# First-chunk ordering of the pooled-score matmuls against the evacuation of the transposed coefficients

A Trainium2 kernel in raw Bass, reviewed for correctness before it was run.

## The reference

~~~python
import numpy as np
import jax
import jax.numpy as jnp
def _softmax(x, axis=-1):
    return jax.nn.softmax(x, axis=axis)
def _gelu(x):
    return jax.nn.gelu(x, approximate=True)
def _silu(x):
    return jax.nn.silu(x)
def _sigmoid(x):
    return jax.nn.sigmoid(x)
def _layernorm(x, axis=-1, eps=1e-05):
    m = jnp.mean(x, axis=axis, keepdims=True)
    v = jnp.var(x, axis=axis, keepdims=True)
    return (x - m) / jnp.sqrt(v + eps)
def _scatter_add(tgt, idx, src, axis=0):
    return tgt.at[idx].add(src)
def _segment_sum(src, seg, n):
    return jax.ops.segment_sum(src, seg, n)
kernel_name = 'mk_dlrm_tower_d1_rec_r8_939ece'
def setup_inputs(seed: int=0):
    np.random.seed(seed)
    _w = jnp.asarray
    def _rec_inputs():
        import jax
        import jax.numpy as jnp
        _tk = jax.random.key(seed)
        dense_ctx = jax.random.normal(jax.random.fold_in(_tk, 190), (512, 16), jnp.float32)
        ids = jnp.stack([jax.random.randint(jax.random.fold_in(_tk, 200 + f), (512,), 0, v, jnp.int32) for f, v in enumerate([1000, 125000, 12500, 125000, 1250, 125000, 12500, 1250, 125000, 1000, 125000, 12500, 1000, 125000, 1250, 1000, 125000, 12500, 1000, 12500, 1000, 1000, 1250, 1000, 1000, 1000])], axis=1)
        tbl_0 = 0.05 * jax.random.normal(jax.random.fold_in(_tk, 500 + 0), (1000, 32), jnp.float32)
        tbl_1 = 0.05 * jax.random.normal(jax.random.fold_in(_tk, 500 + 1), (125000, 32), jnp.float32)
        tbl_2 = 0.05 * jax.random.normal(jax.random.fold_in(_tk, 500 + 2), (12500, 32), jnp.float32)
        tbl_3 = 0.05 * jax.random.normal(jax.random.fold_in(_tk, 500 + 3), (125000, 32), jnp.float32)
        tbl_4 = 0.05 * jax.random.normal(jax.random.fold_in(_tk, 500 + 4), (1250, 32), jnp.float32)
        tbl_5 = 0.05 * jax.random.normal(jax.random.fold_in(_tk, 500 + 5), (125000, 32), jnp.float32)
        tbl_6 = 0.05 * jax.random.normal(jax.random.fold_in(_tk, 500 + 6), (12500, 32), jnp.float32)
        tbl_7 = 0.05 * jax.random.normal(jax.random.fold_in(_tk, 500 + 7), (1250, 32), jnp.float32)
        tbl_8 = 0.05 * jax.random.normal(jax.random.fold_in(_tk, 500 + 8), (125000, 32), jnp.float32)
        tbl_9 = 0.05 * jax.random.normal(jax.random.fold_in(_tk, 500 + 9), (1000, 32), jnp.float32)
        tbl_10 = 0.05 * jax.random.normal(jax.random.fold_in(_tk, 500 + 10), (125000, 32), jnp.float32)
        tbl_11 = 0.05 * jax.random.normal(jax.random.fold_in(_tk, 500 + 11), (12500, 32), jnp.float32)
        tbl_12 = 0.05 * jax.random.normal(jax.random.fold_in(_tk, 500 + 12), (1000, 32), jnp.float32)
        tbl_13 = 0.05 * jax.random.normal(jax.random.fold_in(_tk, 500 + 13), (125000, 32), jnp.float32)
        tbl_14 = 0.05 * jax.random.normal(jax.random.fold_in(_tk, 500 + 14), (1250, 32), jnp.float32)
        tbl_15 = 0.05 * jax.random.normal(jax.random.fold_in(_tk, 500 + 15), (1000, 32), jnp.float32)
        tbl_16 = 0.05 * jax.random.normal(jax.random.fold_in(_tk, 500 + 16), (125000, 32), jnp.float32)
        tbl_17 = 0.05 * jax.random.normal(jax.random.fold_in(_tk, 500 + 17), (12500, 32), jnp.float32)
        tbl_18 = 0.05 * jax.random.normal(jax.random.fold_in(_tk, 500 + 18), (1000, 32), jnp.float32)
        tbl_19 = 0.05 * jax.random.normal(jax.random.fold_in(_tk, 500 + 19), (12500, 32), jnp.float32)
        tbl_20 = 0.05 * jax.random.normal(jax.random.fold_in(_tk, 500 + 20), (1000, 32), jnp.float32)
        tbl_21 = 0.05 * jax.random.normal(jax.random.fold_in(_tk, 500 + 21), (1000, 32), jnp.float32)
        tbl_22 = 0.05 * jax.random.normal(jax.random.fold_in(_tk, 500 + 22), (1250, 32), jnp.float32)
        tbl_23 = 0.05 * jax.random.normal(jax.random.fold_in(_tk, 500 + 23), (1000, 32), jnp.float32)
        tbl_24 = 0.05 * jax.random.normal(jax.random.fold_in(_tk, 500 + 24), (1000, 32), jnp.float32)
        tbl_25 = 0.05 * jax.random.normal(jax.random.fold_in(_tk, 500 + 25), (1000, 32), jnp.float32)
        _rk = jax.random.fold_in(_tk, 7)
        W_top1 = 0.0606339 * jax.random.normal(jax.random.fold_in(_tk, 801), (272, 512), jnp.float32)
        W_top2 = 0.0441942 * jax.random.normal(jax.random.fold_in(_tk, 802), (512, 256), jnp.float32)
        W_top3 = 0.0625 * jax.random.normal(jax.random.fold_in(_tk, 803), (256, 1), jnp.float32)
        b_top1 = jnp.zeros((512,), jnp.float32)
        b_top2 = jnp.zeros((256,), jnp.float32)
        return (dense_ctx, ids, tbl_0, tbl_1, tbl_2, tbl_3, tbl_4, tbl_5, tbl_6, tbl_7, tbl_8, tbl_9, tbl_10, tbl_11, tbl_12, tbl_13, tbl_14, tbl_15, tbl_16, tbl_17, tbl_18, tbl_19, tbl_20, tbl_21, tbl_22, tbl_23, tbl_24, tbl_25, W_top1, b_top1, W_top2, b_top2, W_top3)
    dense_ctx, ids, tbl_0, tbl_1, tbl_2, tbl_3, tbl_4, tbl_5, tbl_6, tbl_7, tbl_8, tbl_9, tbl_10, tbl_11, tbl_12, tbl_13, tbl_14, tbl_15, tbl_16, tbl_17, tbl_18, tbl_19, tbl_20, tbl_21, tbl_22, tbl_23, tbl_24, tbl_25, W_top1, b_top1, W_top2, b_top2, W_top3 = _rec_inputs()
    def _L0_rec_setup():
        import jax, jax.numpy as jnp
        import numpy as np
        M_FIELDS = 26
        H1 = 128
        H2 = 128
        BATCH = 256
        EMB_K = 32
        def _cin_layer(x_prev, x0, W, b):
            return jnp.einsum('bik,bjk,hij->bhk', x_prev, x0, W) + b[None, :, None]
        key = jax.random.key(seed)
        k0, k1, k2, k3, k4 = jax.random.split(key, 5)
        inputs = jax.random.normal(k0, (BATCH, M_FIELDS, EMB_K), dtype=jnp.float32)
        W1 = jax.random.normal(k1, (H1, M_FIELDS, M_FIELDS), dtype=jnp.float32) * 0.05
        b1 = jax.random.normal(k2, (H1,), dtype=jnp.float32) * 0.05
        W2 = jax.random.normal(k3, (H2, H1, M_FIELDS), dtype=jnp.float32) * 0.05
        b2 = jax.random.normal(k4, (H2,), dtype=jnp.float32) * 0.05
        return {'inputs': inputs, 'W1': W1, 'b1': b1, 'W2': W2, 'b2': b2}
    _L0_rec_all = _L0_rec_setup()
    _L0_rec_in = {k: v for k, v in _L0_rec_all.items() if k in ('W1', 'b1', 'W2', 'b2')}
    del _L0_rec_all
    return {'dense_ctx': dense_ctx, 'ids': ids, 'tbl_0': tbl_0, 'tbl_1': tbl_1, 'tbl_2': tbl_2, 'tbl_3': tbl_3, 'tbl_4': tbl_4, 'tbl_5': tbl_5, 'tbl_6': tbl_6, 'tbl_7': tbl_7, 'tbl_8': tbl_8, 'tbl_9': tbl_9, 'tbl_10': tbl_10, 'tbl_11': tbl_11, 'tbl_12': tbl_12, 'tbl_13': tbl_13, 'tbl_14': tbl_14, 'tbl_15': tbl_15, 'tbl_16': tbl_16, 'tbl_17': tbl_17, 'tbl_18': tbl_18, 'tbl_19': tbl_19, 'tbl_20': tbl_20, 'tbl_21': tbl_21, 'tbl_22': tbl_22, 'tbl_23': tbl_23, 'tbl_24': tbl_24, 'tbl_25': tbl_25, 'W_top1': W_top1, 'b_top1': b_top1, 'W_top2': W_top2, 'b_top2': b_top2, 'W_top3': W_top3, 'L0_rec_W1': _L0_rec_in['W1'], 'L0_rec_b1': _L0_rec_in['b1'], 'L0_rec_W2': _L0_rec_in['W2'], 'L0_rec_b2': _L0_rec_in['b2']}
def reference(dense_ctx, ids, tbl_0, tbl_1, tbl_2, tbl_3, tbl_4, tbl_5, tbl_6, tbl_7, tbl_8, tbl_9, tbl_10, tbl_11, tbl_12, tbl_13, tbl_14, tbl_15, tbl_16, tbl_17, tbl_18, tbl_19, tbl_20, tbl_21, tbl_22, tbl_23, tbl_24, tbl_25, W_top1, b_top1, W_top2, b_top2, W_top3, L0_rec_W1, L0_rec_b1, L0_rec_W2, L0_rec_b2):
    import jax
    import jax.numpy as jnp
    def _L0_rec_ref(inputs, W1, b1, W2, b2):
        import jax, jax.numpy as jnp
        import numpy as np
        M_FIELDS = 26
        H1 = 128
        H2 = 128
        BATCH = 256
        EMB_K = 32
        def _cin_layer(x_prev, x0, W, b):
            return jnp.einsum('bik,bjk,hij->bhk', x_prev, x0, W) + b[None, :, None]
        x1 = _cin_layer(inputs, inputs, W1, b1)
        x2 = _cin_layer(x1, inputs, W2, b2)
        res = jnp.concatenate([x1, x2], axis=1)
        return jnp.sum(res, axis=-1)
    e = jnp.stack([tbl_0[ids[:, 0]], tbl_1[ids[:, 1]], tbl_2[ids[:, 2]], tbl_3[ids[:, 3]], tbl_4[ids[:, 4]], tbl_5[ids[:, 5]], tbl_6[ids[:, 6]], tbl_7[ids[:, 7]], tbl_8[ids[:, 8]], tbl_9[ids[:, 9]], tbl_10[ids[:, 10]], tbl_11[ids[:, 11]], tbl_12[ids[:, 12]], tbl_13[ids[:, 13]], tbl_14[ids[:, 14]], tbl_15[ids[:, 15]], tbl_16[ids[:, 16]], tbl_17[ids[:, 17]], tbl_18[ids[:, 18]], tbl_19[ids[:, 19]], tbl_20[ids[:, 20]], tbl_21[ids[:, 21]], tbl_22[ids[:, 22]], tbl_23[ids[:, 23]], tbl_24[ids[:, 24]], tbl_25[ids[:, 25]]], axis=1)
    z = _L0_rec_ref(e, L0_rec_W1, L0_rec_b1, L0_rec_W2, L0_rec_b2)
    z = z.reshape(z.shape[0], -1)
    h = jnp.concatenate([z, dense_ctx], axis=1)
    h = jnp.maximum(h @ W_top1 + b_top1, 0.0)
    h = jnp.maximum(h @ W_top2 + b_top2, 0.0)
    y = h @ W_top3
    return y
_drawn_inputs = setup_inputs
def setup_inputs(seed=0):
    import zlib
    import numpy as np
    out = dict(_drawn_inputs(seed))
    spreads = {'b_top1': (0.0, 0.8), 'b_top2': (0.0, 0.8)}
    factors = {'tbl_0': 8.0,
     'tbl_1': 8.0,
     'tbl_2': 8.0,
     'tbl_3': 8.0,
     'tbl_4': 8.0,
     'tbl_5': 8.0,
     'tbl_6': 8.0,
     'tbl_7': 8.0,
     'tbl_8': 8.0,
     'tbl_9': 8.0,
     'tbl_10': 8.0,
     'tbl_11': 8.0,
     'tbl_12': 8.0,
     'tbl_13': 8.0,
     'tbl_14': 8.0,
     'tbl_15': 8.0,
     'tbl_16': 8.0,
     'tbl_17': 8.0,
     'tbl_18': 8.0,
     'tbl_19': 8.0,
     'tbl_20': 8.0,
     'tbl_21': 7.69,
     'tbl_22': 8.0,
     'tbl_23': 8.0,
     'tbl_24': 8.0,
     'tbl_25': 8.0,
     'L0_rec_W1': 7.893,
     'L0_rec_W2': 3.924,
     'dense_ctx': 5.185}
    for name, (base, spread) in spreads.items():
        noise = np.random.default_rng([zlib.crc32(name.encode()), seed]).standard_normal(out[name].shape)
        drawn = base * np.exp(spread * noise) if base else spread * noise
        out[name] = jnp.asarray(drawn.astype(out[name].dtype))
    for name, factor in factors.items():
        out[name] = (out[name] * factor).astype(out[name].dtype)
    return out
~~~

## The kernel before

This version failed with a data race:

~~~text
PsumBankConflict: PSUM bank conflict (core 0): PE WRITE(bank4) and the earlier Activation READ(bank4) both use PSUM bank 4, partitions 0-31, and nothing orders them: the earlier instruction is Activation instruction #68 and engine PE is only synchronized with Activation instructions through #66. Two engines may not access one 2048-byte PSUM bank within the same 32-partition quadrant at the same time, reads included and whether or not their bytes overlap (here partitions 0-127 on Activation and 0-127 on PE): the bank is one single-ported RAM per partition and the hardware does not arbitrate. On trn2 the NEFF runs to completion and NRT reports TRAINIUM_NC_ERROR_TYPE_PSUM_COLLISION (NRT_EXEC_COMPLETED_WITH_ERR, code 1004), a colliding read can return corrupted data and a colliding Activation or DVE write is mostly dropped; measured for every pairing of a PE write, an Activation read or write and a DVE read or write in one block, clean across quadrants and across banks. Order the two with a semaphore wait, or put them on different banks. (neuron-cc's scheduler fences such pairs, in a pass concourse does not run; Tile serializes the accesses to each PSUM bank.)
Prior Instruction I-723 : ACT Activation wait:S[turned]>=11 out=[dt.float32@v_x_set+512:[[640, 128], [1, 128]]] in=[dt.float32@bank4_set:[[512, 128], [1, 128]], 0, 1, 0] func=ActivationFunctionType.Copy  update:S[turned_out]++1
[cut]
~~~

~~~python
import concourse.bass as bass
from concourse import mybir
from concourse.alu_op_type import AluOpType as ALU
from contextlib import ExitStack
FIELDS, K, BATCH, HID = 26, 32, 512, 128
CHUNK = 128
CHUNKS = BATCH // CHUNK
QUADS = 4
GROUPS = CHUNK // QUADS
STARTS, SIZES = (0, 10, 18), (10, 8, 8)
D, E, F = 0, 1, 2
PARTS = (E, F, D)
ND, NE, NF = SIZES
TRI = [n * (n + 1) // 2 for n in SIZES]
ROWS_AT = (0, TRI[0], TRI[0] + TRI[1])
ONE = sum(TRI)
NY = ONE + 1
NEF = NE * NF
NX = NEF + NE + NF
CY = FIELDS + 1
CX = ND + 1
PCOLS = NY + NX
CROSS = NEF + ND * (NE + NF)
MROWS = CROSS // 2
DEEP = ND // 2
RCOLS = NY + CROSS
WRAP = tuple(n // 2 - 1 for n in SIZES)
EMB_AT = (0, ND + WRAP[0], ND + NE + WRAP[0] + WRAP[1])
EMB_COLS = FIELDS + sum(WRAP)
YB, XB = 4, 8
U1, U2 = 512, 256
def shift_row(part, s):
    n = SIZES[part]
    return ROWS_AT[part] + (s * n if s <= n // 2 else (n - s) * n + s)
def tower_kernel(nc, dense_t, ids, tables, w_top1, b_top1, w_top2, b_top2, w_top3, w1, b1, w2t, b2, out):
    f32, i32 = mybir.dt.float32, mybir.dt.int32
    ACT = mybir.ActivationFunctionType
    assert NY == 128 and NEF == 64 and NE == NF and CROSS == NE * (ND + NF) + NF * ND and ND % 2 == 0
    with ExitStack() as ctx:
        def sb(name, shape, dt=f32):
            return ctx.enter_context(nc.sbuf_tensor(name, shape, dt))
        def sem(name):
            return ctx.enter_context(nc.semaphore(name))
        def view(t, offset, dims, at=0, parts=128):
            row = 1
            for n in t.shape[1:]:
                row *= n
            return bass.AP(t, at * row + offset, [[row, parts]] + [list(d) for d in dims])
        ids_all = sb("ids_all", [128, CHUNKS, FIELDS], i32)
        rows = sb("rows", [128, FIELDS, K])
        emb = sb("emb", [128, GROUPS, EMB_COLS])
        blk = sb("blk", [128, GROUPS, QUADS, CY])
        prod = sb("prod", [128, GROUPS, PCOLS])
        t_y = sb("t_y", [NY, CY, CHUNK])
        t_x = sb("t_x", [128, 1 + DEEP, CHUNK])
        t_f = sb("t_f", [128, ND, CHUNK])
        w1_raw = sb("w1_raw", [128, FIELDS, FIELDS])
        wq = sb("wq", [128, FIELDS, FIELDS])
        w2 = sb("w2", [128, FIELDS, HID])
        wq_y = sb("wq_y", [128, NY])
        wq_cross = sb("wq_cross", [128, 3, CROSS])
        r = sb("r", [128, FIELDS, RCOLS])
        s_x = sb("s_x", [128, ND, NEF])
        v_y = sb("v_y", [NY, FIELDS, HID])
        v_x = sb("v_x", [2 * NEF, DEEP, HID])
        u_y = sb("u_y", [NY, HID])
        u_m = sb("u_m", [MROWS, 2, HID])
        m_x = sb("m_x", [MROWS, 2, CHUNK])
        ident = sb("ident", [128, 128])
        b2_col = sb("b2_col", [128, 1])
        kb2 = sb("kb2", [128, 1])
        z = sb("z", [128, 2, CHUNK])
        dense = sb("dense", [16, BATCH])
        wt1 = sb("wt1", [128, 2, U1])
        wt1d = sb("wt1d", [16, U1])
        bt1 = sb("bt1", [128, U1 // 128])
        wt2 = sb("wt2", [128, U1 // 128, U2])
        bt2 = sb("bt2", [128, U2 // 128])
        wt3 = sb("wt3", [128, U2 // 128])
        h1 = sb("h1", [128, U1 // 128, CHUNK])
        h2 = sb("h2", [128, U2 // 128, CHUNK])
        y = sb("y", [1, BATCH])
        bank = [ctx.enter_context(nc.psum_tensor(f"bank{n}", [128, 512], f32)) for n in range(8)]
        ps_y, ps_x = bank[0:2], bank[2:4]
        ps_z = bank[4:6]
        ps_h1 = (bank[6], bank[7], bank[4], bank[5])
        ps_h2, ps_out = (bank[6], bank[7]), bank[4]
        ids_loaded, w1_loaded, w2_loaded, b1_loaded = sem("ids_loaded"), sem("w1_loaded"), sem("w2_loaded"), sem("b1_loaded")
        mlp_loaded, b2_loaded = sem("mlp_loaded"), sem("b2_loaded")
        rows_in = [sem(f"rows_in{p}") for p in range(3)]
        rows_used = [sem(f"rows_used{p}") for p in range(3)]
        presets = sem("presets")
        ident_ready = sem("ident_ready")
        dve_done = sem("dve_done")
        wq_ready = sem("wq_ready")
        cross_mm, cross_out = sem("cross_mm"), sem("cross_out")
        cross_added = sem("cross_added")
        turned, turned_out = sem("turned"), sem("turned_out")
        kb2_ready = sem("kb2_ready")
        pairs_ready = sem("pairs_ready")
        blk_copied = sem("blk_copied")
        prod_ready = sem("prod_ready")
        y_mm, x_mm = sem("y_mm"), sem("x_mm")
        y_out, x_out = sem("y_out"), sem("x_out")
        z2_mm, z1_mm, z2_out, z1_out = sem("z2_mm"), sem("z1_mm"), sem("z2_out"), sem("z1_out")
        m_moved = sem("m_moved")
        h1_mm, h1_out, h2_mm, h2_out = sem("h1_mm"), sem("h1_out"), sem("h2_mm"), sem("h2_out")
        out_mm, out_out, stored = sem("out_mm"), sem("out_out"), sem("stored")
        NYB, NXB = GROUPS // YB, GROUPS // XB
        TURN_U = [("uy", 0, 1), ("um", 0, 2)]
        TURN_V = [("vy", n, min(4, FIELDS - n)) for n in range(0, FIELDS, 4)] + [("vx", n, min(4, DEEP - n)) for n in range(0, DEEP, 4)]
        U1T, U2T = U1 // 128, U2 // 128
        M_LOADS = (1 + ND) * 16
        CROSS_BANKS = 6
        TURN_BANKS = (6, 7) + (5, 4, 6, 7, 0, 1, 2, 3, 4)
        GATED = 5
        block = ctx.enter_context(nc.Block())
        @block.sync
        def _(sp):
            sp.dma_start(ids_all[:, :, :], ids.rearrange("(c p) f -> p c f", p=CHUNK)).then_inc(ids_loaded, 16)
            sp.dma_start(w1_raw[:, :, :], w1).then_inc(w1_loaded, 16)
            half = FIELDS // 2
            sp.dma_start(w2[:, 0:half, :], w2t[:, 0:half, :]).then_inc(w2_loaded, 16)
            sp.dma_start(w2[:, half:, :], w2t[:, half:, :]).then_inc(w2_loaded, 16)
            sp.dma_start(wt1[:, :, :], w_top1[0:2 * HID, :].rearrange("(t p) n -> p t n", p=128)).then_inc(mlp_loaded, 16)
            sp.dma_start(wt1d[:, :], w_top1[2 * HID:, :]).then_inc(mlp_loaded, 16)
            sp.dma_start(dense[:, :], dense_t).then_inc(mlp_loaded, 16)
            sp.dma_start(wt2[:, :, :], w_top2.rearrange("(t p) n -> p t n", p=128)).then_inc(mlp_loaded, 16)
            sp.dma_start(bt1[:, :], b_top1).then_inc(mlp_loaded, 16)
            sp.dma_start(bt2[:, :], b_top2).then_inc(mlp_loaded, 16)
            sp.dma_start(wt3[:, :], w_top3).then_inc(mlp_loaded, 16)
            def move_m(c, first):
                sp.wait_ge(x_out, NXB * (c + 1))
                if not first:
                    sp.wait_ge(z1_mm, c)
                sp.dma_start(m_x[0:NEF, 0, :], t_x[NEF:2 * NEF, 0, :]).then_inc(m_moved, 16)
                for j in range(ND):
                    n, row = divmod(NEF + j * (NE + NF), MROWS)
                    sp.dma_start(m_x[row:row + NE + NF, n, :], t_f[NEF:NX, j, :]).then_inc(m_moved, 16)
            move_m(0, True)
            with sp.Fori(1, CHUNKS) as c:
                move_m(c, False)
            sp.wait_ge(out_out, CHUNKS)
            sp.dma_start(out, y[:, :]).then_inc(stored, 16)
            sp.wait_ge(stored, 16)
        MLP_LOADS = 7 * 16
        @block.gpsimd
        def _(pool):
            pool.memset(ident[:, :], 0.0).then_inc(ident_ready, 1)
            pool.wait_ge(ident_ready, 1)
            pool.affine_select(out=ident[:, :], in_=ident[:, :], compare_op=ALU.not_equal, fill=1.0, base=0,
                               pattern=[[-1, 128]], channel_multiplier=1).then_inc(ident_ready, 1)
            pool.wait_ge(ids_loaded, 16)
            for c in range(CHUNKS):
                for p in PARTS:
                    if c > 0:
                        pool.wait_ge(rows_used[p], c)
                    for f in range(STARTS[p], STARTS[p] + SIZES[p]):
                        pool.indirect_dma_start(
                            rows[:, f, :], None, tables[f],
                            bass.IndirectOffsetOnAxis(ap=ids_all[:, c, f:f + 1], axis=0)).then_inc(rows_in[p], 16)
        def diagonal(part, s):
            return view(wq, STARTS[part] * (FIELDS + 1) + s, [(FIELDS + 1, SIZES[part] - s)])
        def blk_views(p, q):
            here = slice(32 * q, 32 * q + 32)
            return (blk[here, :, q, 1 + STARTS[p]:1 + STARTS[p] + SIZES[p]],
                    emb[here, :, EMB_AT[p]:EMB_AT[p] + SIZES[p]])
        @block.vector
        def _(dve):
            steps = [0]
            def settle(instruction):
                steps[0] += 1
                instruction.then_inc(dve_done, 1)
                dve.wait_ge(dve_done, steps[0])
            dve.wait_ge(w1_loaded, 16)
            settle(dve.tensor_tensor(wq[:, :, :], w1_raw[:, :, :], w1_raw[:, :, :].rearrange("p a b -> p b a"), ALU.add))
            settle(dve.tensor_copy(view(wq, 0, [(FIELDS + 1, FIELDS)]), view(w1_raw, 0, [(FIELDS + 1, FIELDS)])))
            d0, e0, f0 = STARTS
            for p in range(3):
                for s in range(SIZES[p]):
                    at = shift_row(p, s)
                    dve.tensor_copy(wq_y[:, at:at + SIZES[p] - s], diagonal(p, s))
            def block_of(out_t, offset, a0, na, c0, nc_):
                step = nc_
                if isinstance(offset, tuple):
                    offset, step = offset
                return dve.tensor_copy(view(out_t, offset, [(step, na), (1, nc_)]), wq[:, a0:a0 + na, c0:c0 + nc_])
            block_of(wq_cross, 0, e0, NE, f0, NF)
            block_of(wq_cross, NEF, d0, ND, e0, NE + NF)
            block_of(wq_cross, (CROSS, ND + NF), e0, NE, d0, ND)
            block_of(wq_cross, (CROSS + ND, ND + NF), e0, NE, f0, NF)
            block_of(wq_cross, CROSS + NE * (ND + NF), f0, NF, d0, ND)
            block_of(wq_cross, 2 * CROSS, f0, NF, d0, ND + NE)
            block_of(wq_cross, 2 * CROSS + NF * (ND + NE), e0, NE, d0, ND).then_inc(wq_ready, 1)
            settle(dve.memset(blk[:, :, :, :], 0.0))
            for q in range(QUADS):
                dve.memset(blk[32 * q:32 * q + 32, :, q, 0:1], 1.0)
            dve.memset(prod[:, :, ONE:ONE + 1], 1.0).then_inc(presets, 1)
            def products(c, first):
                for p in PARTS:
                    at, size = STARTS[p], SIZES[p]
                    dve.wait_ge(rows_in[p], 16 * size * (c + 1))
                    col = EMB_AT[p]
                    if not first:
                        dve.wait_ge(blk_copied, 2 * c)
                    dve.transpose(emb[:, :, col + size:col + size + WRAP[p]].rearrange("p g f -> p f g"),
                                  rows[:, at:at + WRAP[p], :])
                    dve.transpose(emb[:, :, col:col + size].rearrange("p g f -> p f g"),
                                  rows[:, at:at + size, :]).then_inc(rows_used[p], 1)
                    dve.wait_ge(rows_used[p], c + 1)
                    if p == PARTS[0] and not first:
                        dve.wait_ge(y_mm, NYB * c)
                    if p == D:
                        for q in range(QUADS):
                            dve.tensor_copy(*blk_views(p, q))
                    n, rows_at, gs = size, ROWS_AT[p], (EMB_COLS, GROUPS)
                    shifts = (n + 1) // 2
                    last = dve.tensor_tensor(view(prod, rows_at, [(PCOLS, GROUPS), (n, shifts), (1, n)]),
                                             view(emb, col, [gs, (0, shifts), (1, n)]),
                                             view(emb, col, [gs, (1, shifts), (1, n)]), ALU.mult)
                    if n % 2 == 0:
                        last = dve.tensor_tensor(prod[:, :, rows_at + n * shifts:rows_at + n * shifts + n // 2],
                                                 emb[:, :, col:col + n // 2], emb[:, :, col + n // 2:col + n], ALU.mult)
                    if p == F:
                        dve.tensor_tensor(view(prod, NY, [(PCOLS, GROUPS), (NF, NE), (1, NF)]),
                                          view(emb, EMB_AT[E], [gs, (1, NE), (0, NF)]),
                                          view(emb, EMB_AT[F], [gs, (0, NE), (1, NF)]), ALU.mult)
                        last = dve.tensor_copy(view(prod, NY + NEF, [(PCOLS, GROUPS), (NE, 2), (1, NE)]),
                                               view(emb, EMB_AT[E], [gs, (EMB_AT[F] - EMB_AT[E], 2), (1, NE)]))
                        last.then_inc(pairs_ready, 1)
                last.then_inc(prod_ready, 1)
            products(0, True)
            dve.wait_ge(cross_out, FIELDS)
            other, single = NY, NY + NEF
            wide = ND + NE
            def add_cross(which):
                for s in range(which, ND):
                    rows_at = shift_row(D, s)
                    dst = view(r, e0 * RCOLS + rows_at, [(1, ND - s), (RCOLS, NE + NF)])
                    src = single + ((s * RCOLS) if which == 0 else s * (NE + NF))
                    dve.tensor_tensor(dst, dst, view(r, src, [(RCOLS + NE + NF, ND - s), (1, NE + NF)]), ALU.add)
                part_row = ROWS_AT[F] - ROWS_AT[E]
                part_src = NE * RCOLS
                for s in range(which, NE):
                    rows_at, n = shift_row(E, s), NE - s
                    src = e0 * RCOLS + other + ((s * RCOLS) if which == 0 else s * wide)
                    dst = view(r, rows_at, [(part_row, 2), (1, n), (RCOLS, ND)])
                    dve.tensor_tensor(dst, dst, view(r, src, [(part_src, 2), (RCOLS + wide, n), (1, ND)]), ALU.add)
                    dst = view(r, f0 * RCOLS + rows_at, [(part_row - part_src, 2), (1, n), (RCOLS, NE)])
                    dve.tensor_tensor(dst, dst, view(r, src + ND, [(part_src, 2), (RCOLS + wide, n), (1, NE)]), ALU.add)
                dst = view(r, NY, [(NF, NE), (1, NF), (RCOLS, ND)])
                tail = NY + NE * wide
                if which == 0:
                    src = view(r, f0 * RCOLS + tail, [(ND, NE), (RCOLS, NF), (1, ND)])
                else:
                    src = view(r, e0 * RCOLS + tail, [(RCOLS, NE), (ND, NF), (1, ND)])
                sum_t = dst if which == 0 else view(s_x, 0, [(NF, NE), (1, NF), (NEF, ND)])
                return dve.tensor_tensor(sum_t, dst, src, ALU.add)
            settle(add_cross(0))
            add_cross(1).then_inc(cross_added, 1)
            with dve.Fori(1, CHUNKS) as c:
                products(c, False)
        @block.scalar
        def _(act):
            act.dma_start(wq_y[:, ONE:ONE + 1], b1).then_inc(b1_loaded, 16)
            act.dma_start(b2_col[:, :], b2).then_inc(b2_loaded, 16)
            act.wait_ge(b2_loaded, 16)
            act.activation(kb2[:, :], b2_col[:, :], ACT.Copy, scale=float(K)).then_inc(kb2_ready, 1)
            act.wait_ge(kb2_ready, 1)
            def turn_out(turns, first):
                for n, (what, c0, m) in enumerate(turns):
                    dst = {"uy": None, "um": u_m, "vx": v_x, "vy": v_y}[what]
                    src = bank[TURN_BANKS[first + n]]
                    act.wait_ge(turned, first + n + 1)
                    if what == "uy":
                        ins = act.activation(u_y[:, :], src[0:NY, 0:HID], ACT.Copy)
                    else:
                        ins = act.activation(dst[:, c0:c0 + m, :].rearrange("p c h -> p (c h)"),
                                             src[0:dst.shape[0], 0:m * HID], ACT.Copy)
                    ins.then_inc(turned_out, 1)
            def blk_copy(c, first):
                for p in (E, F):
                    act.wait_ge(rows_used[p], c + 1)
                    if not first:
                        act.wait_ge(y_mm, NYB * c)
                    for q in range(QUADS):
                        ins = act.activation(*blk_views(p, q), ACT.Copy)
                    ins.then_inc(blk_copied, 1)
            def t_out(c, between=None):
                for n in range(NYB):
                    if between:
                        between(c - 1, n)
                    act.wait_ge(y_mm, NYB * c + n + 1)
                    act.activation(
                        view(t_y, n * YB, [(32, QUADS), (CHUNK, CY), (1, YB)], parts=NY),
                        view(ps_y[n % 2], 0, [(CY, QUADS), (1, CY), (QUADS * CY, YB)], parts=NY),
                        ACT.Copy).then_inc(y_out, 1)
                    if n < NXB:
                        m = n
                        act.wait_ge(x_mm, NXB * c + m + 1)
                        for dst, first_slot, first_col, step, cols, at, src_at, parts in (
                                (t_x, 0, 0, 2, 1 + DEEP, NEF, 0, NEF),
                                (t_x, 1, 1, 2, DEEP, 0, 0, NEF),
                                (t_f, 0, 1, 1, ND, NEF, NEF, NE + NF)):
                            ins = act.activation(
                                view(dst, first_slot * CHUNK + m * XB, [(32, QUADS), (CHUNK, cols), (1, XB)], at, parts),
                                view(ps_x[m % 2], first_col, [(CX, QUADS), (step, cols), (QUADS * CX, XB)], src_at, parts),
                                ACT.Copy)
                        ins.then_inc(x_out, 1)
            def z_out(c, which, mm, done, bias):
                act.wait_ge(mm, c + 1)
                if bias is None:
                    act.activation(z[:, which, :], ps_z[which][:, 0:CHUNK], ACT.Copy).then_inc(done, 1)
                else:
                    act.activation(z[:, which, :], ps_z[which][:, 0:CHUNK], ACT.Identity, bias=bias).then_inc(done, 1)
            def relu(c, tiles, mm, done, dst, src, bias):
                for t in range(tiles):
                    act.wait_ge(mm, tiles * c + t + 1)
                    act.activation(dst[:, t, :], src[t][:, 0:CHUNK], ACT.Relu,
                                   bias=bias[:, t:t + 1]).then_inc(done, 1)
            def out_copy(c):
                act.wait_ge(out_mm, c + 1)
                act.activation(y[0:1, bass.ts(c, CHUNK)], ps_out[0:1, 0:CHUNK], ACT.Copy).then_inc(out_out, 1)
            def perceptron(c, step):
                if step == 0:
                    relu(c, U1T, h1_mm, h1_out, h1, ps_h1, bt1)
                    relu(c, U2T, h2_mm, h2_out, h2, ps_h2, bt2)
                if step == 2:
                    out_copy(c)
            for c in range(FIELDS):
                act.wait_ge(cross_mm, c + 1)
                act.activation(r[:, c, :], bank[c % CROSS_BANKS][:, 0:RCOLS], ACT.Copy).then_inc(cross_out, 1)
                if c == FIELDS - GATED - 1:
                    turn_out(TURN_U, 0)
                    act.wait_ge(presets, 1)
                    blk_copy(0, True)
            t_out(0)
            turn_out(TURN_V, len(TURN_U))
            blk_copy(1, False)
            act.wait_ge(mlp_loaded, MLP_LOADS)
            z_out(0, 0, z1_mm, z1_out, None)
            z_out(0, 1, z2_mm, z2_out, kb2[:, 0:1])
            with act.Fori(1, CHUNKS - 1) as c:
                t_out(c, perceptron)
                blk_copy(c + 1, False)
                z_out(c, 0, z1_mm, z1_out, None)
                z_out(c, 1, z2_mm, z2_out, kb2[:, 0:1])
            t_out(CHUNKS - 1, perceptron)
            z_out(CHUNKS - 1, 0, z1_mm, z1_out, None)
            z_out(CHUNKS - 1, 1, z2_mm, z2_out, kb2[:, 0:1])
            for step in range(NYB):
                perceptron(CHUNKS - 1, step)
        @block.tensor
        def _(pe):
            part_of = [p for p in range(3) for _ in range(SIZES[p])]
            pe.wait_ge(wq_ready, 1)
            pe.wait_ge(w2_loaded, 32)
            pe.wait_ge(b1_loaded, 16)
            busy = {4: (turned_out, 2), 6: (y_out, NYB), 8: (x_out, NXB), 10: (turned_out, 4)}
            def turn(turns, first):
                for n, (what, c0, m) in enumerate(turns):
                    at = first + n
                    if at in busy:
                        pe.wait_ge(*busy[at])
                    ps = bank[TURN_BANKS[at]]
                    for j in range(m):
                        if what == "uy":
                            src = wq_y[:, :]
                        elif what == "um":
                            src = wq_cross[:, D, j * MROWS:(j + 1) * MROWS]
                        elif what == "vy":
                            src = r[:, c0 + j, 0:NY]
                        else:
                            src = view(s_x, 2 * (c0 + j) * NEF, [(1, 2 * NEF)])
                        ins = pe.transpose(ps[0:{"um": MROWS}.get(what, 128), j * HID:(j + 1) * HID], src, ident[:, :])
                    ins.then_inc(turned, 1)
            def t_matmuls(c, first, between=None):
                pe.wait_ge(prod_ready, c + 1)
                pe.wait_ge(blk_copied, 2 * (c + 1))
                for n in range(NYB):
                    if between:
                        between(c - 1, n)
                    if not first or n >= 2:
                        pe.wait_ge(y_out, NYB * c + n - 1)
                    for j in range(YB):
                        g = n * YB + j
                        ins = pe.matmul(ps_y[n % 2][0:NY, j * QUADS * CY:(j + 1) * QUADS * CY], prod[:, g, 0:NY],
                                        blk[:, g, :, :].rearrange("p q c -> p (q c)"), start=True, stop=True)
                    ins.then_inc(y_mm, 1)
                    if n < NXB:
                        m = n
                        if not first or m >= 2:
                            pe.wait_ge(x_out, NXB * c + m - 1)
                        for j in range(XB):
                            g = m * XB + j
                            ins = pe.matmul(ps_x[m % 2][0:NX, j * QUADS * CX:(j + 1) * QUADS * CX], prod[:, g, NY:],
                                            blk[:, g, :, 0:CX], start=True, stop=True)
                        ins.then_inc(x_mm, 1)
            def z_matmuls(c, first):
                pe.wait_ge(y_out, NYB * (c + 1))
                if not first:
                    pe.wait_ge(z2_out, c)
                for j in range(FIELDS):
                    if first and j % 4 == 0:
                        pe.wait_ge(turned_out, len(TURN_U) + j // 4 + 1)
                    pe.matmul(ps_z[1][:, 0:CHUNK], v_y[:, j, :], t_y[:, 1 + j, :], start=(j == 0), stop=False)
                if not first:
                    pe.wait_ge(out_out, c)
                pe.matmul(ps_z[0][:, 0:CHUNK], u_y[:, :], t_y[:, 0, :], start=True, stop=False)
                pe.wait_ge(m_moved, M_LOADS * (c + 1))
                for j in range(2):
                    ins = pe.matmul(ps_z[0][:, 0:CHUNK], u_m[:, j, :], m_x[:, j, :], start=False, stop=(j == 1))
                ins.then_inc(z1_mm, 1)
                pe.wait_ge(x_out, NXB * (c + 1))
                if first:
                    pe.wait_ge(turned_out, len(TURN_U) + len(TURN_V))
                for j in range(DEEP):
                    ins = pe.matmul(ps_z[1][:, 0:CHUNK], v_x[:, j, :], t_x[:, 1 + j, :], start=False, stop=(j == DEEP - 1))
                ins.then_inc(z2_mm, 1)
            def mlp1(c):
                pe.wait_ge(z1_out, c + 1)
                for tiles in (range(2), range(2, U1T)):
                    for t in tiles:
                        ps = ps_h1[t][:, 0:CHUNK]
                        pe.matmul(ps, wt1d[:, t * 128:(t + 1) * 128], dense[:, bass.ts(c, CHUNK)], start=True, stop=False)
                        pe.matmul(ps, wt1[:, 0, t * 128:(t + 1) * 128], z[:, 0, :], start=False, stop=False)
                    if tiles[0] == 0:
                        pe.wait_ge(z2_out, c + 1)
                    for t in tiles:
                        pe.matmul(ps_h1[t][:, 0:CHUNK], wt1[:, 1, t * 128:(t + 1) * 128], z[:, 1, :],
                                  start=False, stop=True).then_inc(h1_mm, 1)
            def mlp2(c):
                for t in range(U2T):
                    for k in range(U1T):
                        if t == 0:
                            pe.wait_ge(h1_out, U1T * c + k + 1)
                        ins = pe.matmul(ps_h2[t][:, 0:CHUNK], wt2[:, k, t * 128:(t + 1) * 128],
                                        h1[:, k, :], start=(k == 0), stop=(k == U1T - 1))
                    ins.then_inc(h2_mm, 1)
            def mlp3(c):
                for k in range(U2T):
                    pe.wait_ge(h2_out, U2T * c + k + 1)
                    ins = pe.matmul(ps_out[0:1, 0:CHUNK], wt3[:, k:k + 1], h2[:, k, :], start=(k == 0), stop=(k == U2T - 1))
                ins.then_inc(out_mm, 1)
            def perceptron(c, step):
                if step == 1:
                    mlp3(c)
            for c in range(FIELDS):
                if c == FIELDS - GATED:
                    pe.wait_ge(ident_ready, 2)
                    turn(TURN_U, 0)
                    pe.wait_ge(pairs_ready, 1)
                if c >= CROSS_BANKS:
                    pe.wait_ge(cross_out, c - CROSS_BANKS + 1)
                ps = bank[c % CROSS_BANKS]
                pe.matmul(ps[:, 0:NY], w2[:, c, :], wq_y[:, :], start=True, stop=True)
                pe.matmul(ps[:, NY:RCOLS], w2[:, c, :], wq_cross[:, part_of[c], :], start=True, stop=True).then_inc(cross_mm, 1)
            pe.wait_ge(cross_out, FIELDS)
            t_matmuls(0, True)
            pe.wait_ge(cross_added, 1)
            turn(TURN_V, len(TURN_U))
            pe.wait_ge(mlp_loaded, MLP_LOADS)
            z_matmuls(0, True)
            with pe.Fori(1, CHUNKS) as c:
                pe.wait_ge(pairs_ready, c + 1)
                mlp1(c - 1)
                mlp2(c - 1)
                t_matmuls(c, False, perceptron)
                z_matmuls(c, False)
            mlp1(CHUNKS - 1)
            mlp2(CHUNKS - 1)
            mlp3(CHUNKS - 1)
def kernel(**inputs):
    import numpy as np
    import concourse.bacc as bacc
    from concourse.bass_utils import run_bass_kernel_spmd
    nc = bacc.Bacc("TRN2", target_bir_lowering=False, num_devices=1)
    laid_out = {
        "dense_t": np.ascontiguousarray(np.transpose(inputs["dense_ctx"])),
        "ids": np.ascontiguousarray(inputs["ids"]),
        "w_top1": np.ascontiguousarray(inputs["W_top1"]),
        "b_top1": np.ascontiguousarray(np.transpose(np.reshape(inputs["b_top1"], (4, 128)))),
        "w_top2": np.ascontiguousarray(inputs["W_top2"]),
        "b_top2": np.ascontiguousarray(np.transpose(np.reshape(inputs["b_top2"], (2, 128)))),
        "w_top3": np.ascontiguousarray(np.transpose(np.reshape(inputs["W_top3"], (2, 128)))),
        "w1": np.ascontiguousarray(inputs["L0_rec_W1"]),
        "b1": np.ascontiguousarray(np.reshape(inputs["L0_rec_b1"], (128, 1))),
        "w2t": np.ascontiguousarray(np.transpose(inputs["L0_rec_W2"], (1, 2, 0))),
        "b2": np.ascontiguousarray(np.reshape(inputs["L0_rec_b2"], (128, 1))),
    }
    for f in range(FIELDS):
        laid_out[f"tbl_{f}"] = np.ascontiguousarray(inputs[f"tbl_{f}"])
    dram = {name: nc.dram_tensor(name, a.shape, mybir.dt.from_np(a.dtype), kind="ExternalInput").ap()
            for name, a in laid_out.items()}
    out = nc.dram_tensor("scores", (1, BATCH), mybir.dt.float32, kind="ExternalOutput").ap()
    tower_kernel(nc, dram["dense_t"], dram["ids"], [dram[f"tbl_{f}"] for f in range(FIELDS)],
                 dram["w_top1"], dram["b_top1"], dram["w_top2"], dram["b_top2"], dram["w_top3"],
                 dram["w1"], dram["b1"], dram["w2t"], dram["b2"], out)
    result = run_bass_kernel_spmd(nc, [laid_out], core_ids=[0])
    return np.reshape(result.results[0]["scores"], (BATCH, 1))
~~~

## The change

The kernel computes a two-layer CIN plus a top MLP in 128-row chunks, with the CIN weights folded into coefficients that are transposed once through borrowed PSUM banks. The previous version let the first chunk's `u_y` matmul write bank 4 while the Scalar engine could still be copying the last transpose out of it. The change moves the wait for all eleven evacuations ahead of that matmul. The same wait also covers the later `v_x` matmuls, so their own copy of it is removed.

~~~diff
--- before.py
+++ after.py
@@ -403,18 +403,18 @@
                 for j in range(FIELDS):
                     if first and j % 4 == 0:
                         pe.wait_ge(turned_out, len(TURN_U) + j // 4 + 1)
                     pe.matmul(ps_z[1][:, 0:CHUNK], v_y[:, j, :], t_y[:, 1 + j, :], start=(j == 0), stop=False)
-                if not first:
+                if first:
+                    pe.wait_ge(turned_out, len(TURN_U) + len(TURN_V))
+                else:
                     pe.wait_ge(out_out, c)
                 pe.matmul(ps_z[0][:, 0:CHUNK], u_y[:, :], t_y[:, 0, :], start=True, stop=False)
                 pe.wait_ge(m_moved, M_LOADS * (c + 1))
                 for j in range(2):
                     ins = pe.matmul(ps_z[0][:, 0:CHUNK], u_m[:, j, :], m_x[:, j, :], start=False, stop=(j == 1))
                 ins.then_inc(z1_mm, 1)
                 pe.wait_ge(x_out, NXB * (c + 1))
-                if first:
-                    pe.wait_ge(turned_out, len(TURN_U) + len(TURN_V))
                 for j in range(DEEP):
                     ins = pe.matmul(ps_z[1][:, 0:CHUNK], v_x[:, j, :], t_x[:, 1 + j, :], start=False, stop=(j == DEEP - 1))
                 ins.then_inc(z2_mm, 1)
             def mlp1(c):
~~~

## The check

The check is the build for the chip, then a run in the instruction-level simulator with its race detector on. The run must end, and the outputs must be finite and agree with the reference within bounds. The ways it can end:

A. it passes
B. a data race: two accesses to the same memory (SBUF, PSUM or DRAM) that nothing orders, a PSUM bank conflict among them
C. a semaphore race: a wait that different increments can meet, or an increment or clear that is not ordered with a wait and can change what the wait sees
D. deadlock or hang: instructions wait on each other for ever, whether the build finds the cycle, the simulator stops, or the run times out
E. NaN or inf turns up in an output or on the way
F. wrong values: finite, but they differ from the reference by more than the check allows
G. a read of memory that was never written or still holds another tile's data, or an access out of bounds
H. the build refuses the kernel: no space, an operand or instruction that the hardware rules do not allow, or a check of the builder such as low-precision accumulation
I. the chip stops the program with an error

## The review, before the run

**Reported conflict.** `TURN_BANKS` is (6, 7, 5, 4, 6, 7, 0, 1, 2, 3, 4). `TURN_U` has 2 entries and `TURN_V` has 7 + 2, so turn index 10 is the last and uses bank 4. ACT reads that bank after `turned >= 11`. `ps_z[0]` is also bank 4. PE now runs `pe.wait_ge(turned_out, len(TURN_U) + len(TURN_V))`, which is 11, before the `u_y` matmul. The eleventh `turned_out` increment sits on exactly that ACT read, so the pair is ordered.

**Bank 5, first chunk.** The `v_y` matmuls start earlier, but j = 0 waits for `turned_out >= 3`, and the third turn is the one in bank 5. Each j divisible by 4 waits for its own `v_y` tile, up to 9. The moved wait also precedes the `v_x` reads, so deleting the later copy loses nothing.

**Deadlock from the earlier wait.** ACT reaches 11 through `turn_out(TURN_V, ...)`, which follows `t_out(0)` and waits only on `turned`. PE has issued all eleven turns before `z_matmuls`. ACT's `blk_copy(1)` and `z_out` come afterwards. No cycle.

**Other bank reuse in turns.** Indices 4 and 5 wait for `turned_out` 2, indices 6 and 7 for `y_out` 8, indices 8 and 9 for `x_out` 4, and index 10 for `turned_out` 4. Each covers the previous reader.

**Banks on later trips, which the earlier run had not reached.**
- Bank 4 goes z1, h1 tile 2, `ps_out`, z1. `z1_out` precedes h1, `mlp2` waits for all `h1_out`, and `pe.wait_ge(out_out, c)` precedes the next z1.
- Bank 5 goes z2, h1 tile 3, z2. `z2_out` is waited for in the first tile group, and the fourth `h1_out` in `mlp2`.
- Banks 6 and 7 go h1, h2, h1. `h1_out` at k = 0 frees bank 6, and all four counts have been met before bank 7 is rewritten. `mlp3` waits for `h2_out` before the next `mlp1`.
- Banks 0 to 3 use `NYB * c + n - 1` and `NXB * c + m - 1`, exactly the count of the block two earlier. On chunk 1 the turn reads are covered by 11.

**SBUF reuse.** Rewriting `t_y`, `t_x` and `t_f` waits for the next chunk's `y_mm` or `x_mm`. PE issues those after `z_matmuls`, which itself waits for `m_moved`. `m_x` is refilled after `z1_mm >= c`. `prod` and `blk` wait for `y_mm >= 8c`; all x blocks precede the last y block in PE order. `emb` waits for `blk_copied >= 2c`, and `rows` for `rows_used >= c`. `z`, `h1` and `h2` are rewritten only after matmul semaphores that follow their readers.

**Counts.** `m_moved` gets 11 × 16 = 176 per chunk, and the next set is issued only after PE consumed the last. `rows_in` gets 16 × size per chunk. `mlp_loaded` is 112. ACT covers chunks 0, 1–2 and 3, and the final eight `perceptron` steps supply the fourth `out_out`. All engines drain.

**Layouts.** 55 + 36 + 36 + 1 = 128 y rows, with 80 x rows. The wrap columns (4, 3, 3) reach the largest shift. In `add_cross`, both orders of each DD·EF, EE·D, FF·D and E·F pairing land on the matching pair row, and `s = 0` is added once. `t_x` slots pair D fields 2j and 2j+1 as `s_x` does. `m_x` rows 64 + 16j split at 112 match `u_m`.

**Uninitialised reads.** Slot 0 of `t_x`, rows 0–63, is never written, but nothing reads it. `blk`, `prod` and `m_x` are fully written.

**Numerics.** Everything is fp32; b1 enters through the ones row (sum 32) and b2 through `kb2` = 32·b2.

**Least trusted place.** The rotation of bank 4 among z1, h1 tile 2 and `ps_out` inside the dynamic loops deserves the least trust, since its readers are released by three different semaphores. The counts above close it.

Chances: A 90, B 4, C 1, D 1, E 0.5, F 2, G 0.5, H 0.5, I 0.5.
Forecast: A.

## The result

The version passed the check.

## Why

**The reported pair.** `TURN_BANKS` is (6, 7, 5, 4, 6, 7, 0, 1, 2, 3, 4). There are 2 + 9 = 11 turns, so the last one uses bank 4. Its Scalar read waits for `S[turned]>=11` and writes `v_x_set+512`. A `v_x` row holds 5 × 128 elements, so that is slot 4, the last `v_x` tile.

In the old version the highest `turned_out` wait before the `u_y` matmul came from the `v_y` loop at j = 24, which is 2 + 6 + 1 = 9. The message says PE was synchronized through #66 while the read was #68. That gap of two fits counts 9 and 11.

The printed text cuts off the PE instruction. From the code, the first PE write to bank 4 after the turns is `pe.matmul(ps_z[0][:, 0:CHUNK], u_y[:, :], ...)`. The new `pe.wait_ge(turned_out, len(TURN_U) + len(TURN_V))` stands before it and asks for 11. Asking for 10 would have left the same read open.

**The removed wait.** PE meets the moved wait earlier in the same instruction stream, and `turned_out` only rises. The `v_x` reads that follow are therefore still ordered after both `v_x` evacuations. Later trips call `z_matmuls(c, False)`, and `v_x` is not written again.

**No cycle.** In Scalar order, `turn_out(TURN_V, len(TURN_U))` stands after `t_out(0)` and before `blk_copy(1, False)` and `z_out(0, 0, ...)`. In PE order, `turn(TURN_V, len(TURN_U))` stands before `z_matmuls(0, True)`. Scalar can reach count 11 with nothing from `z_matmuls`. Had `z_out(0, 0, ...)` stood before `turn_out` on Scalar, it would wait for `z1_mm` while PE, which raises `z1_mm`, waited for `turned_out` 4 at turn index 10.

**Two open accumulation groups.** The z2 group opens at `v_y` j = 0 and closes after `v_x`, and the z1 group starts and stops between them. `ps_z = bank[4:6]` puts them in separate banks. At separate columns of one shared bank, z1's `start=True` would have cleared z2's written-bits, as the Trainium skill's "PSUM — Partial Sum Buffer" describes. The first `v_x` matmul would then have overwritten the partial sum.

**Bank 4 on later trips.** It serves z1, then h1 tile 2, then `ps_out`, then z1 again. These hand-overs are held by `z1_out`, by `pe.wait_ge(h1_out, U1T * c + k + 1)` in `mlp2`, and by `pe.wait_ge(out_out, c)`. The last one has a second cover. On Scalar, `out_copy` runs at step 2 of the next chunk's `t_out`, before that chunk's last six `y_out` increments, and `z_matmuls` already waits for all of them with `pe.wait_ge(y_out, NYB * (c + 1))`. In the first chunk `y_out` gives no such cover, because `turn_out(TURN_V, len(TURN_U))` follows `t_out(0)`.

**Evidence.** The version before failed on bank 4. The version after differs only in where this wait stands, and it passed. That settles that the wait cures the reported conflict and that no further fault showed in the checked run. It does not by itself show that 11 is the least count that would do, which rests on reading the code, nor what the earlier stall costs in time. A run without the `out_out` wait and a run with other input values were not run.

## On a chip

No chip run is shown. By the Trainium skill's "PSUM — Partial Sum Buffer", hardware neither arbitrates nor stalls when two engines use one bank and quadrant at once, so freedom from collisions rests on the semaphore waits in the code and on the simulator's race check. The closeness of the values and the running time on silicon are left open; nothing shown measures them.

## The review in hindsight

The forecast of A was right. The deciding step was mapping turn index 10 to bank 4 and matching it with the new wait: "The eleventh `turned_out` increment sits on exactly that ACT read, so the pair is ordered." The review then checked the two things that moving a wait can break. It confirmed that the later `v_x` reads are still covered, and that Scalar can reach 11 without anything from `z_matmuls`.

Following banks 4 to 7 through the later trips was also needed, because the earlier failure arose in the first chunk and said nothing reliable about the loop.

One omission is real. The review does not say that the z1 accumulation group runs inside the still open z2 group. That is safe here because `ps_z` names two banks, and a line on `start=True` clearing a whole bank would have closed it.

## What to carry to other kernels

When a wait is moved earlier to order a reused PSUM bank, find the last reader of that bank and check that the wait's count reaches that reader's own increment, or another increment that can only come after that read is complete. Then check that the engine that raises the count can get there without anything the waiting engine issues after the wait, and that the instructions the wait used to guard still come after it. Where accumulation groups overlap in time, check that they lie in different banks, since a group's start clears the written-bits of the whole bank in the quadrants it writes.
